# A change to a kernel

A Trainium2 kernel in Tile for eight cores. Each change is traced through the code before it is run; then its result is given, and at the end why.

## The reference

~~~python
import numpy as np
import jax
import jax.numpy as jnp
def _softmax(x, axis=-1):
    return jax.nn.softmax(x, axis=axis)
def _gelu(x):
    return jax.nn.gelu(x, approximate=True)
def _silu(x):
    return jax.nn.silu(x)
def _sigmoid(x):
    return jax.nn.sigmoid(x)
def _layernorm(x, axis=-1, eps=1e-05):
    m = jnp.mean(x, axis=axis, keepdims=True)
    v = jnp.var(x, axis=axis, keepdims=True)
    return (x - m) / jnp.sqrt(v + eps)
def _scatter_add(tgt, idx, src, axis=0):
    return tgt.at[idx].add(src)
def _segment_sum(src, seg, n):
    return jax.ops.segment_sum(src, seg, n)
kernel_name = 'mk_cond_seq_d1_seqx_r2_bbc130'
def setup_float32(seed: int=0):
    np.random.seed(seed)
    _w = jnp.asarray
    def _rec_inputs():
        import jax
        import jax.numpy as jnp
        _rk = jax.random.key(0)
        x = -0.0002928 + 1 * jax.random.normal(jax.random.fold_in(_rk, 1), (2, 2048, 512), jnp.float32)
        _lenS = 2048 - jax.random.randint(jax.random.fold_in(_rk, 7), (2,), 0, max(1, 2048 // 4) + 1, jnp.int32)
        _lenS2 = 2048 - jax.random.randint(jax.random.fold_in(_rk, 8), (2,), 0, max(1, 2048 // 4) + 1, jnp.int32)
        cond_1024 = 0.000887014 + 1.03683 * jax.random.normal(jax.random.fold_in(_rk, 11), (2, 512), jnp.float32)
        return (x, cond_1024)
    x, cond_1024 = _rec_inputs()
    def _L0_cond_setup():
        import jax, jax.numpy as jnp
        import numpy as np
        D = 512
        H = 16
        DH = D // H
        FF = int(D * 2.0)
        EPS = 1e-06
        def _ln(t):
            mu = jnp.mean(t, axis=-1, keepdims=True)
            var = jnp.mean((t - mu) ** 2, axis=-1, keepdims=True)
            return (t - mu) * jax.lax.rsqrt(var + EPS)
        key = jax.random.key(0)
        ks = jax.random.split(key, 16)
        B, L = (2, 1024)
        s = 0.02
        return {'x': jax.random.normal(ks[0], (B, L, D), jnp.float32), 'c': jax.random.normal(ks[1], (B, 1, D), jnp.float32), 'Wq': jax.random.normal(ks[2], (D, D), jnp.float32) * s, 'bq': jnp.zeros((D,), jnp.float32), 'Wk': jax.random.normal(ks[3], (D, D), jnp.float32) * s, 'bk': jnp.zeros((D,), jnp.float32), 'Wv': jax.random.normal(ks[4], (D, D), jnp.float32) * s, 'bv': jnp.zeros((D,), jnp.float32), 'Wo': jax.random.normal(ks[5], (D, D), jnp.float32) * s, 'bo': jnp.zeros((D,), jnp.float32), 'W1': jax.random.normal(ks[6], (D, FF), jnp.float32) * s, 'b1': jnp.zeros((FF,), jnp.float32), 'W2': jax.random.normal(ks[7], (FF, D), jnp.float32) * s, 'b2': jnp.zeros((D,), jnp.float32), 'Wada': jax.random.normal(ks[8], (D, 6 * D), jnp.float32) * s, 'bada': jnp.zeros((6 * D,), jnp.float32)}
    _L0_cond_all = _L0_cond_setup()
    _L0_cond_in = {k: v for k, v in _L0_cond_all.items() if k in ('Wq', 'bq', 'Wk', 'bk', 'Wv', 'bv', 'Wo', 'bo', 'W1', 'b1', 'W2', 'b2', 'Wada', 'bada')}
    del _L0_cond_all
    return {'x': x, 'cond_1024': cond_1024, 'L0_cond_Wq': _L0_cond_in['Wq'], 'L0_cond_bq': _L0_cond_in['bq'], 'L0_cond_Wk': _L0_cond_in['Wk'], 'L0_cond_bk': _L0_cond_in['bk'], 'L0_cond_Wv': _L0_cond_in['Wv'], 'L0_cond_bv': _L0_cond_in['bv'], 'L0_cond_Wo': _L0_cond_in['Wo'], 'L0_cond_bo': _L0_cond_in['bo'], 'L0_cond_W1': _L0_cond_in['W1'], 'L0_cond_b1': _L0_cond_in['b1'], 'L0_cond_W2': _L0_cond_in['W2'], 'L0_cond_b2': _L0_cond_in['b2'], 'L0_cond_Wada': _L0_cond_in['Wada'], 'L0_cond_bada': _L0_cond_in['bada']}
def reference_float32(x, cond_1024, L0_cond_Wq, L0_cond_bq, L0_cond_Wk, L0_cond_bk, L0_cond_Wv, L0_cond_bv, L0_cond_Wo, L0_cond_bo, L0_cond_W1, L0_cond_b1, L0_cond_W2, L0_cond_b2, L0_cond_Wada, L0_cond_bada):
    import jax
    import jax.numpy as jnp
    def _L0_cond_ref(x, c, Wq, bq, Wk, bk, Wv, bv, Wo, bo, W1, b1, W2, b2, Wada, bada):
        import jax, jax.numpy as jnp
        import numpy as np
        D = 512
        H = 16
        DH = D // H
        FF = int(D * 2.0)
        EPS = 1e-06
        def _ln(t):
            mu = jnp.mean(t, axis=-1, keepdims=True)
            var = jnp.mean((t - mu) ** 2, axis=-1, keepdims=True)
            return (t - mu) * jax.lax.rsqrt(var + EPS)
        B, L, _ = x.shape
        ada = jax.nn.silu(c) @ Wada + bada
        shift_msa, scale_msa, gate_msa, shift_mlp, scale_mlp, gate_mlp = jnp.split(ada, 6, axis=-1)
        h = _ln(x) * (1.0 + scale_msa) + shift_msa
        q = (h @ Wq + bq).reshape(B, L, H, DH)
        k = (h @ Wk + bk).reshape(B, L, H, DH)
        v = (h @ Wv + bv).reshape(B, L, H, DH)
        scale = 1.0 / np.sqrt(DH).astype(np.float32)
        scores = jnp.einsum('blhe,bshe->bhls', q, k)
        A = jax.nn.softmax(scale * scores, axis=-1)
        out = jnp.einsum('bhls,bshd->blhd', A, v)
        out = jnp.transpose(out, (0, 2, 1, 3)).reshape(B, L, H * DH)
        x = x + gate_msa * (out @ Wo + bo)
        h2 = _ln(x) * (1.0 + scale_mlp) + shift_mlp
        m = jax.nn.gelu(h2 @ W1 + b1, approximate=False) @ W2 + b2
        return x + gate_mlp * m
    x = _L0_cond_ref(x, cond_1024[:, None, :], L0_cond_Wq, L0_cond_bq, L0_cond_Wk, L0_cond_bk, L0_cond_Wv, L0_cond_bv, L0_cond_Wo, L0_cond_bo, L0_cond_W1, L0_cond_b1, L0_cond_W2, L0_cond_b2, L0_cond_Wada, L0_cond_bada)
    return x
_drawn_inputs = setup_float32
def setup_float32(seed=0):
    import zlib
    import numpy as np
    out = dict(_drawn_inputs(seed))
    spreads = {'L0_cond_bq': (0.0, 0.8),
     'L0_cond_bk': (0.0, 0.8),
     'L0_cond_bv': (0.0, 0.666),
     'L0_cond_bo': (0.0, 0.272),
     'L0_cond_b1': (0.0, 0.72),
     'L0_cond_b2': (0.0, 0.296),
     'L0_cond_bada': (0.0, 0.318)}
    factors = {'L0_cond_Wq': 8.0, 'L0_cond_Wk': 8.0, 'L0_cond_Wv': 3.212}
    for name, (base, spread) in spreads.items():
        noise = np.random.default_rng([zlib.crc32(name.encode()), seed]).standard_normal(out[name].shape)
        drawn = base * np.exp(spread * noise) if base else spread * noise
        out[name] = jnp.asarray(drawn.astype(out[name].dtype))
    for name, factor in factors.items():
        out[name] = (out[name] * factor).astype(out[name].dtype)
    return out
def setup_inputs():
    return {k: jnp.asarray(v).astype(jnp.bfloat16) for k, v in setup_float32(0).items()}
def reference(**inputs):
    out = reference_float32(**{k: v.astype(jnp.float32) for k, v in inputs.items()})
    return jax.tree.map(lambda v: v.astype(jnp.bfloat16), out)
~~~

## The kernel

This version passes the check below.

~~~python
from concourse import mybir
import concourse.bass as bass
from concourse.masks import make_identity
BF = mybir.dt.bfloat16
F32 = mybir.dt.float32
AF = mybir.ActivationFunctionType
OP = mybir.AluOpType
PE = mybir.EngineType.PE
ACT = mybir.EngineType.Activation
GROUPS = [list(range(8))]
D, L, FF = 512, 2048, 1024
EPS = 1e-6
SCALE = 32 ** -0.5
SHIFT = 400.0
SUM_MIN, SUM_MAX = 1e-28, 1e33
def input_shard_spec():
    hp = ("core_b", "hbm")
    return {
        "x": ("core_a", None, None),
        "L0_cond_Wada": (None, ("core_a", "core_b", "hbm")),
        "L0_cond_bada": (("core_a", "core_b", "hbm"),),
        "L0_cond_Wq": (None, hp),
        "L0_cond_Wk": (None, hp),
        "L0_cond_Wv": (None, hp),
        "L0_cond_bq": (hp,),
        "L0_cond_bk": (hp,),
        "L0_cond_bv": (hp,),
    }
def kernel(tc, ins, outs):
    nc = tc.nc
    x, cond = ins["x"], ins["cond_1024"]
    W = {k: ins["L0_cond_" + k] for k in
         ("Wq", "bq", "Wk", "bk", "Wv", "bv", "Wo", "bo", "W1", "b1", "W2", "b2", "Wada", "bada")}
    out = outs[0]
    pid = nc.partition_id()
    with tc.sbuf_pool(name="const", bufs=1) as cp, tc.sbuf_pool(name="work", bufs=2) as wp, \
            tc.psum_pool(name="ps", bufs=1) as ps, tc.manual_schedule():
        nc.scalar.preload_act_table_set("natural_log_exp_and_others")
        ident = cp.tile([128, 128], BF, name="ident")
        make_identity(nc, ident[:])
        bsel = nc.vector.partition_id() // 4
        xg = [cp.tile([128, 2, 2, 512], BF, name=f"xg{g}") for g in range(4)]
        rowa = cp.tile([16, 128], BF, name="rowa")
        rowb = cp.tile([16, 128], BF, name="rowb")
        wada = cp.tile([128, 4, 384], BF, name="wada")
        wqkv = cp.tile([128, 3, 4, 128], BF, name="wqkv")
        wo = cp.tile([128, 4, 512], BF, name="wo")
        w1 = cp.tile([128, 4, 1024], BF, name="w1")
        w2 = cp.tile([128, 8, 512], BF, name="w2")
        bvb = cp.tile([128, 128], BF, name="bvb")
        brow = cp.tile([128, 2, 512], BF, name="brow")
        xown = cp.tile([128, 4, 512], BF, name="xown")
        xv = x[0].rearrange("(i b m a t) d -> a b i t m d", b=2, m=2, a=2, t=2)
        def ldx(g, t, eng):
            eng.dma_start(out=xg[g][:, t], in_=xv[g // 2, g % 2, :, t])
        def row(v):
            return v.rearrange("(k p) -> k p", p=128)
        nc.scalar.dma_start(out=rowa[0:8, :], in_=cond.rearrange("b (k p) -> (b k) p", p=128))
        nc.scalar.dma_start(out=rowa[8:11, :], in_=row(W["bada"][:]))
        nc.sync.dma_start(out=wada[:], in_=W["Wada"][:, :].rearrange("(k p) d -> p k d", p=128))
        ldx(0, 0, nc.sync)
        ldx(0, 1, nc.sync)
        def ldw(i):
            return nc.sync.dma_start(out=wqkv[:, i], in_=W[("Wq", "Wk", "Wv")[i]][:, :].rearrange("(k p) d -> p k d", p=128))
        ldw(1)
        ldw(0)
        nc.scalar.dma_start(out=rowb[0:1, :], in_=row(W["bq"][:]))
        nc.scalar.dma_start(out=rowb[1:2, :], in_=row(W["bk"][:]))
        nc.scalar.dma_start(out=rowb[2:10, :], in_=row(W["b1"][:]))
        def late_loads():
            first = ldw(2)
            nc.sync.dma_start(out=bvb[:], in_=W["bv"][:].rearrange("(o d) -> o d", o=1).broadcast_to([128, 128]))
            for g in (1, 2, 3):
                for t in range(2):
                    ldx(g, t, nc.sync)
            nc.sync.dma_start(out=wo[:], in_=W["Wo"][:, :].rearrange("(k p) d -> p k d", p=128))
            nc.sync.dma_start(out=w1[:], in_=W["W1"][:, :].rearrange("(k p) d -> p k d", p=128))
            nc.sync.dma_start(out=w2[:], in_=W["W2"][:, :].rearrange("(k p) d -> p k d", p=128))
            for i, src in enumerate((W["bo"][:], W["b2"][:])):
                nc.sync.dma_start(out=brow[:, i, :], in_=src.rearrange("(o d) -> o d", o=1).broadcast_to([128, 512]))
            nc.sync.dma_start(
                out=xown[:],
                in_=x[0].rearrange("(j h p) d -> p h j d", j=4, p=128)[:, :, bass.ds(pid % 4, 1), :].rearrange("p h j d -> p h (j d)"))
            return first
        zeros = cp.tile([128, 512], BF, name="zeros")
        nc.vector.memset(zeros[:], 0.0)
        ones = cp.tile([128, 128], BF, name="ones")
        nc.vector.memset(ones[:], 1.0)
        mhalf = cp.tile([128, 4], F32, name="mhalf")
        nc.gpsimd.memset(mhalf[:], -0.5)
        QT = cp.tile([128, 4, 512], BF, name="QT")
        KT = cp.tile([128, 2048], BF, name="KT")
        VO = cp.tile([128, 16, 4, 64], BF, name="VO")
        nc.gpsimd.memset(VO[:].rearrange("p t h e -> p (t h) e")[:, :, 32:64], 1.0)
        Q2 = [cp.tile([128, 2, 512], BF, name=f"Q2_{h}") for h in range(2)]
        K2 = [cp.tile([128, 2048], BF, name=f"K2_{h}") for h in range(2)]
        nc.vector.memset(Q2[0][:], 0.0)
        nc.vector.memset(K2[0][:], 0.0)
        tail = []
        def mtile(name, shape=(128, 512), dt=F32):
            tag = "m"
            if tail:
                tail[0] += 1
                tag = "mS"[tail[0] % 2]
            return ps.tile(list(shape), dt, name=name, tag=tag, bufs=2)
        ada = cp.tile([128, 24], F32, name="ada")
        cols = cp.tile([128, 10], F32, name="cols")
        sc = cp.tile([128, 4, 2], BF, name="sc")
        ca = cp.tile([128, 11], F32, name="ca")
        every = cp.tile([128, 8, 6], F32, name="every")
        def cond1(during):
            pt = mtile("pt", dt=BF)
            nc.tensor.transpose(pt[:, 0:11], rowa[0:11, :], ident[0:11, 0:11])
            nc.vector.tensor_copy(out=ca[:], in_=pt[:, 0:11])
            sg = cp.tile([128, 8], F32, name="sg")
            nc.scalar.activation(out=sg[:], in_=ca[:, 0:8], func=AF.Exp, scale=-1.0)
            during()
            nc.vector.tensor_scalar_add(sg[:], sg[:], 1.0)
            nc.vector.reciprocal(out=sg[:], in_=sg[:])
            nc.vector.tensor_tensor(out=sc[:].rearrange("p k b -> p b k"), in0=sg[:].rearrange("p (b k) -> p b k", b=2),
                                    in1=ca[:, 0:8].rearrange("p (b k) -> p b k", b=2), op=OP.mult)
        def cond2():
            p = mtile("pa", (128, 3, 2))
            for m in range(3):
                for k in range(4):
                    nc.tensor.matmul(p[:, m, :], lhsT=wada[:, k, 128 * m:128 * m + 128], rhs=sc[:, k, :], start=(k == 0), stop=(k == 3))
            mine = cp.tile([128, 2, 3], F32, name="mine")
            made = nc.vector.tensor_tensor(out=mine[:].rearrange("p b m -> p m b"), in0=p[:],
                                           in1=ca[:, 8:11].unsqueeze(2).broadcast_to([128, 3, 2]), op=OP.add)
            with tc.collective(replica_groups=GROUPS, shared_outs=[every[:]], sems=1) as cc:
                (recv,) = cc.sems
                inc = cc.remote_dma_broadcast_einops(every[:], mine[:].rearrange("p b m -> p (b m)"), remote_sem=recv, repeat="R p f -> S p R f")
                cc.wait_inc(recv, inc, acquire=[every[:]])
            clear1()
            first = late_loads()
            tc.add_manual_dep(first.ins, made.ins.name, mybir.DependencyInfo(mybir.DependencyClass.Sync, mybir.DependencyReason.DATA),
                              reason="the bulk loads stay behind the small exchange")
        def cond3():
            pt = mtile("pt2", dt=BF)
            nc.tensor.transpose(pt[:, 0:10], rowb[0:10, :], ident[0:10, 0:10])
            nc.vector.tensor_copy(out=cols[:], in_=pt[:, 0:10])
            nc.vector.tensor_copy(out=ada[:].rearrange("p (r m) -> p r m", r=8), in_=every[:, :, bass.ds(bsel * 3, 3)])
        wqs = cp.tile([128, 3, 4, 128], BF, name="wqs")
        qkb = cp.tile([128, 2], F32, name="qkb")
        vb = cp.tile([128, 128], F32, name="vb")
        sh = cp.tile([128, 4], BF, name="sh")
        s1 = cp.tile([128, 4], F32, name="s1")
        def qkv_weights():
            nc.vector.tensor_scalar_add(s1[:], ada[:, 4:8], 1.0)
            nc.vector.tensor_copy(out=sh[:], in_=ada[:, 0:4])
            for k in range(4):
                nc.vector.tensor_scalar(out=wqs[:, 0:2, k, :], in0=wqkv[:, 0:2, k, :], scalar1=s1[:, k:k + 1], scalar2=None, op0=OP.mult)
            p = mtile("pb")
            for i in range(2):
                for k in range(4):
                    nc.tensor.matmul(p[:, i:i + 1], lhsT=wqkv[:, i, k, :], rhs=sh[:, k:k + 1], start=(k == 0), stop=(k == 3))
            nc.vector.tensor_tensor(out=qkb[:], in0=p[:, 0:2], in1=cols[:, 0:2], op=OP.add)
        def v_weights():
            for k in range(4):
                nc.vector.tensor_scalar(out=wqs[:, 2, k, :], in0=wqkv[:, 2, k, :], scalar1=s1[:, k:k + 1], scalar2=None, op0=OP.mult)
            shb = cp.tile([128, 4, 128], BF, name="shb")
            nc.vector.tensor_copy(out=shb[:], in_=sh[:].unsqueeze(2).broadcast_to([128, 4, 128]))
            p = mtile("pb2")
            for k in range(4):
                nc.tensor.matmul(p[:, 0:128], lhsT=shb[:, k, :], rhs=wqkv[:, 2, k, :], start=(k == 0), stop=(k == 3))
            nc.vector.tensor_tensor(out=vb[:], in0=p[:, 0:128], in1=bvb[:], op=OP.add)
        def rstd_act(mv, rs):
            n = rs.shape[1]
            lv = wp.tile([128, 4], F32, name="lv")
            nc.scalar.activation(out=lv[:, 0:n], in_=mv[:, :, 1], func=AF.Ln, bias=EPS)
            nc.scalar.activation(out=rs, in_=lv[:, 0:n], func=AF.Exp, scale=-0.5)
        def rstd_pool(mv, rs, R=slice(0, 128)):
            n = rs.shape[1]
            ve = wp.tile([128, 4], F32, name="ve")
            nc.vector.tensor_scalar_add(ve[R, 0:n], mv[:, :, 1], EPS)
            nc.gpsimd.tensor_tensor(out=rs, in0=ve[R, 0:n], in1=mhalf[R, 0:n], op=OP.pow)
        def neg_mean(mv, rs, nm):
            nc.vector.scalar_tensor_tensor(out=nm, in0=mv[:, :, 0], scalar=-1.0, in1=rs, op0=OP.mult, op1=OP.mult)
        xns, hTs, stat = {}, {}, {}
        def ln1_bn(g, hf, t):
            xf = xg[g][:].rearrange("p a b d -> p (a b) d")
            if t == 0:
                stat[g, hf] = [wp.tile([128, 2, 6], F32, name="st"), wp.tile([128, 2, 2], F32, name="mv"), wp.tile([128, 2], F32, name="rs")]
            nc.vector.bn_stats(out=stat[g, hf][0][:, t, :], in_=xf[:, 2 * hf + t, :])
        def ln1_rs(g, hf):
            st, mv, rs = stat[g, hf]
            for t in range(2):
                nc.vector.bn_aggr(out=mv[:, t, :], in_=st[:, t, :])
            (rstd_act if g < 2 else rstd_pool)(mv, rs[:])
        def ln1_stats(g, hf):
            for t in range(2):
                ln1_bn(g, hf, t)
            ln1_rs(g, hf)
        def ln1_xn(g, hf):
            if g not in xns:
                xns[g] = wp.tile([128, 4, 512], BF, name="xn")
            xn = xns[g]
            xf = xg[g][:].rearrange("p a b d -> p (a b) d")
            _, mv, rs = stat.pop((g, hf))
            nm = wp.tile([128, 2], F32, name="nm")
            neg_mean(mv, rs[:], nm[:])
            for t in range(2):
                o, x_ = xn[:, 2 * hf + t, :], xf[:, 2 * hf + t, :]
                if g == 0 and hf == 1:
                    nc.scalar.activation(out=o, in_=x_, func=AF.Identity, scale=rs[:, t:t + 1], bias=nm[:, t:t + 1])
                else:
                    eng = nc.gpsimd if (g > 0 and t == 1) else nc.vector
                    eng.tensor_scalar(out=o, in0=x_, scalar1=rs[:, t:t + 1], scalar2=nm[:, t:t + 1], op0=OP.mult, op1=OP.add)
        def tr1(g, t):
            if t == 0:
                hTs[g] = wp.tile([128, 4, 512], BF, name="hT", bufs=2)
            hT, xn = hTs[g], xns[g]
            p = ps.tile([128, 4, 128], BF, name="ptr0", tag="S", bufs=2) if g == 0 else mtile("ptr", (128, 4, 128), BF)
            for k in range(4):
                nc.tensor.transpose(p[:, k, :], xn[:, t, 128 * k:128 * k + 128], ident[:])
            if g < 3 or t % 2 == 1:
                nc.scalar.copy(out=hT[:, :, 128 * t:128 * t + 128], in_=p[:])
            else:
                nc.vector.tensor_copy(out=hT[:, :, 128 * t:128 * t + 128], in_=p[:])
        def proj(g):
            hT = hTs[g]
            a, b = g // 2, g % 2
            def nxt(t):
                if 0 < g < 3:
                    tr1(g + 1, t)
            p = mtile("pk")
            for k in range(4):
                nc.tensor.matmul(p[:], lhsT=wqs[:, 1, k, :], rhs=hT[:, k, :], start=(k == 0), stop=(k == 3))
            kc = slice(512 * g, 512 * g + 512)
            if g < 3:
                nc.scalar.activation(out=KT[:, kc], in_=p[:], func=AF.Identity, bias=qkb[:, 1:2])
            else:
                nc.vector.tensor_scalar(out=KT[:, kc], in0=p[:], scalar1=qkb[:, 1:2], scalar2=None, op0=OP.add)
            for j in range(2):
                nc.gpsimd.tensor_copy(out=K2[0][64 * j:64 * j + 32, kc], in_=KT[0:32, kc])
            if g == 1:
                ln1_stats(3, 0)
            yield 2048
            nxt(0)
            p = mtile("pq", (128, 2, 256))
            for k in range(4):
                nc.tensor.matmul(p[:], lhsT=wqs[:, 0, k, :], rhs=hT[:, k, :], start=(k == 0), stop=(k == 3))
            qc = slice(256 * b, 256 * b + 256)
            if g < 3:
                nc.scalar.activation(out=QT[:, 2 * a:2 * a + 2, qc], in_=p[:], func=AF.Identity, bias=qkb[:, 0:1])
            else:
                nc.vector.tensor_scalar(out=QT[:, 2 * a:2 * a + 2, qc], in0=p[:], scalar1=qkb[:, 0:1], scalar2=None, op0=OP.add)
            for j in range(2):
                nc.gpsimd.tensor_copy(out=Q2[0][64 * j:64 * j + 32, a, qc], in_=QT[0:32, 2 * a + j, qc])
            if g == 1:
                ln1_stats(3, 1)
            yield 2048
            nxt(1)
            p = mtile("pv", (128, 4, 128))
            for t in range(4):
                for k in range(4):
                    nc.tensor.matmul(p[:, t, :], lhsT=hT[:, k, 128 * t:128 * t + 128], rhs=wqs[:, 2, k, :], start=(k == 0), stop=(k == 3))
                if t == 1:
                    nxt(2)
                    yield 1024
            if g == 0:
                ln1_stats(1, 0)
                ln1_stats(1, 1)
            nc.vector.tensor_tensor(out=VO[:, 4 * g:4 * g + 4, :, 0:32], in0=p[:].rearrange("p t (h e) -> p t h e", h=4),
                                    in1=vb[:].rearrange("p (h e) -> p h e", h=4).unsqueeze(1).broadcast_to([128, 4, 4, 32]), op=OP.add)
            nxt(3)
            if g == 1:
                ln1_xn(3, 0)
                ln1_xn(3, 1)
            ready.append(g)
            if g == 3:
                replicate(1)
            yield 2048
        def clear1():
            nc.gpsimd.memset(Q2[1][:], 0.0)
            nc.gpsimd.memset(K2[1][:], 0.0)
        def replicate(h):
            for j in range(2):
                for a in range(2):
                    nc.sync.dma_start(out=Q2[h % 2][64 * j:64 * j + 32, a, :], in_=QT[32 * h:32 * h + 32, 2 * a + j, :])
                nc.sync.dma_start(out=K2[h % 2][64 * j:64 * j + 32, :], in_=KT[32 * h:32 * h + 32, :])
        b1c = cp.tile([128, 8], F32, name="b1c")
        b2r = cp.tile([128, 512], F32, name="b2r")
        xres = cp.tile([128, 4, 512], F32, name="xres")
        gm = cp.tile([128, 2, 512], BF, name="gm")
        def late():
            s2 = cp.tile([128, 4], F32, name="s2")
            sh2 = cp.tile([128, 4], BF, name="sh2")
            nc.vector.tensor_scalar_add(s2[:], ada[:, 16:20], 1.0)
            nc.vector.tensor_copy(out=sh2[:], in_=ada[:, 12:16])
            dgs = []
            for n, c0 in enumerate((8, 20)):
                dg = wp.tile([128, 4, 128], BF, name="dg", bufs=2)
                for m in range(4):
                    nc.vector.tensor_scalar(out=dg[:, m, :], in0=ident[:], scalar1=ada[:, c0 + m:c0 + m + 1], scalar2=None, op0=OP.mult)
                dgs.append(dg)
            yield "d", 2
            yield "lock"
            for n, dg in enumerate(dgs):
                p = mtile("pg")
                nc.tensor.matmul(p[:], lhsT=ones[:], rhs=dg[:].rearrange("p a b -> p (a b)"), start=True, stop=True)
                nc.vector.tensor_copy(out=gm[:, n, :], in_=p[:])
                yield 512
            for k in range(4):
                nc.vector.tensor_tensor(out=wo[:, k, :], in0=wo[:, k, :], in1=gm[:, 0, :], op=OP.mult)
            bor = cp.tile([128, 512], F32, name="bor")
            nc.gpsimd.tensor_tensor(out=bor[:], in0=brow[:, 0, :], in1=gm[:, 0, :], op=OP.mult)
            for c in range(4):
                nc.gpsimd.tensor_tensor(out=xres[:, c, :], in0=xown[:, c, :], in1=bor[:], op=OP.add)
            nc.gpsimd.tensor_tensor(out=b2r[:], in0=brow[:, 1, :], in1=gm[:, 1, :], op=OP.mult)
            for k in range(8):
                nc.gpsimd.tensor_tensor(out=w2[:, k, :], in0=w2[:, k, :], in1=gm[:, 1, :], op=OP.mult)
            p = mtile("pb1")
            for m in range(8):
                for k in range(4):
                    nc.tensor.matmul(p[:, m:m + 1], lhsT=w1[:, k, 128 * m:128 * m + 128], rhs=sh2[:, k:k + 1], start=(k == 0), stop=(k == 3))
                if m % 2:
                    yield 512
            nc.vector.tensor_tensor(out=b1c[:], in0=p[:, 0:8], in1=cols[:, 2:10], op=OP.add)
            for k in range(4):
                nc.vector.tensor_scalar(out=w1[:, k, :], in0=w1[:, k, :], scalar1=s2[:, k:k + 1], scalar2=None, op0=OP.mult)
            yield "unlock", 2
        def q_cols(h, part, j, c0, c1):
            q = Q2[h % 2][64 * j:64 * j + 64]
            if h < 3:
                return q[:, part, c0:c1]
            return q.rearrange("p a (m i) -> p a m i", m=4)[:, :, :, 64 * part:64 * part + 64]
        def s_unit(h, part, segs):
            s = ps.tile([128, 2, 512], F32, name="S", bufs=2)
            for kt, c0, c1, off in segs:
                for j in range(2):
                    for c in range(2):
                        o = s[64 * c:64 * c + 64, j, off:off + c1 - c0]
                        if h == 3:
                            o = o.rearrange("p (a m i) -> p a m i", a=2, m=4)
                        nc.tensor.matmul(o, lhsT=K2[h % 2][64 * j:64 * j + 64, 128 * kt + 64 * c:128 * kt + 64 * c + 64],
                                         rhs=q_cols(h, part, j, c0, c1), start=True, stop=True, skip_group_check=True)
            p = wp.tile([128, 2, 512], BF, name="P", bufs=8)
            nc.scalar.activation(out=p[:], in_=s[:], func=AF.Exp, scale=SCALE, bias=-SHIFT)
            return p
        acc = {}
        def av_unit(h, part, segs, p):
            if (h, part) not in acc:
                acc[h, part] = ps.tile([128, 2, 512], F32, name="acc")
                if (h, part) == (0, 0):
                    for r in range(2):
                        nc.tensor.matmul(acc[h, part][:, r, :], lhsT=zeros[:, 0:128], rhs=zeros[:], start=True, stop=False, skip_group_check=True)
            o = acc[h, part]
            for kt, c0, c1, off in segs:
                for r in range(2):
                    for j in range(2):
                        nc.tensor.matmul(o[64 * j:64 * j + 64, r, c0:c1], lhsT=VO[64 * r:64 * r + 64, kt, h, :],
                                         rhs=p[64 * r:64 * r + 64, j, off:off + c1 - c0],
                                         start=(kt == 0 and (h, part) != (0, 0)), stop=False, skip_group_check=True)
        heads = {}
        lo = cp.tile([128, 16], F32, name="lo")
        hi = cp.tile([128, 16], F32, name="hi")
        nc.gpsimd.memset(lo[:], 1.0)
        nc.gpsimd.memset(hi[:], 1.0)
        pick = cp.tile([128, 128], BF, name="pick")
        nc.gpsimd.memset(pick[:], 0.0)
        for j in range(2):
            nc.gpsimd.memset(pick[64 * j + 32:64 * j + 64, :], 1.0)
        def bad_rows(o, R):
            bad = cp.tile([128, 2, 16], BF, name="bad")
            nc.vector.tensor_scalar(out=bad[:, 0, :], in0=lo[:], scalar1=SUM_MIN, scalar2=None, op0=OP.is_lt)
            nc.vector.tensor_scalar(out=bad[:, 1, :], in0=hi[:], scalar1=SUM_MAX, scalar2=None, op0=OP.is_gt)
            p = mtile("pbad")
            nc.tensor.matmul(p[:, 0:32], lhsT=pick[:], rhs=bad[:].rearrange("p a b -> p (a b)"), start=True, stop=True)
            nc.vector.tensor_reduce(out=o, in_=p[R, 0:32], op=OP.max, axis=mybir.AxisListType.X)
        def normalize(h, part):
            o = acc.pop((h, part))
            if h not in heads:
                heads[h] = wp.tile([128, 4, 128], BF, name="A")
            A = heads[h]
            t0 = wp.tile([128, 512], F32, name="t0", bufs=1)
            t1 = wp.tile([128, 512], F32, name="t1", bufs=1)
            if (h, part) == (3, 1):
                nc.scalar.copy(out=t0[:], in_=o[:, 0, :])
            else:
                nc.vector.tensor_copy(out=t0[:], in_=o[:, 0, :])
            nc.vector.tensor_tensor(out=t1[:], in0=o[:, 1, :], in1=t0[:], op=OP.add)
            zt = wp.tile([128, 16, 32], F32, name="zt", bufs=1)
            nc.vector.transpose(zt[:].rearrange("p a b -> p (a b)"), t1[:])
            rc = wp.tile([128, 16], F32, name="rc", bufs=1)
            nc.vector.tensor_scalar(out=rc[:], in0=zt[:, :, 0], scalar1=SUM_MIN, scalar2=SUM_MAX, op0=OP.max, op1=OP.min)
            nc.vector.reciprocal(out=rc[:], in_=rc[:])
            rz = wp.tile([128, 512], F32, name="rz", bufs=1)
            nc.vector.transpose(rz[:].rearrange("p (a b) -> p a b", b=32), rc[:].unsqueeze(2).broadcast_to([128, 16, 32]))
            for j in range(2):
                ov, zv = t1[64 * j:64 * j + 32, :], rz[64 * j + 32:64 * j + 64, :]
                if h < 3:
                    q = 64 * part + 32 * j
                    nc.vector.tensor_tensor(out=A[q:q + 32].rearrange("p a b -> p (a b)"), in0=ov, in1=zv, op=OP.mult)
                else:
                    for a in range(2):
                        q = 64 * a + 32 * j
                        nc.vector.tensor_tensor(out=A[q:q + 32, :, 64 * part:64 * part + 64],
                                                in0=ov.rearrange("p (a m i) -> p a m i", a=2, m=4)[:, a],
                                                in1=zv.rearrange("p (a m i) -> p a m i", a=2, m=4)[:, a], op=OP.mult)
            nc.vector.tensor_tensor(out=lo[:], in0=lo[:], in1=zt[:, :, 0], op=OP.min)
            nc.vector.tensor_tensor(out=hi[:], in0=hi[:], in1=zt[:, :, 0], op=OP.max)
        us, xbs, ges = {}, {}, {}
        class Prod:
            def __init__(self, name):
                self.p = [mtile(f"{name}{r}") for r in range(1 if tail else 2)]
            def mm(self, rows, cols, lhsT, rhs, start, stop):
                if len(self.p) == 1:
                    nc.tensor.matmul(self.p[0][rows, cols], lhsT=lhsT, rhs=rhs, start=start, stop=stop)
                    return
                for r in range(2):
                    for c in range(rows.start, rows.stop, 64):
                        nc.tensor.matmul(self.p[r][c:c + 64, cols], lhsT=lhsT[64 * r:64 * r + 64, c - rows.start:c - rows.start + 64],
                                         rhs=rhs[64 * r:64 * r + 64], start=start, stop=stop, skip_group_check=True)
            def add(self, out, view, other):
                if len(self.p) == 2:
                    t = wp.tile([128, 512], F32, name="two")
                    nc.vector.tensor_tensor(out=view(t), in0=view(self.p[0]), in1=other, op=OP.add)
                    other = view(t)
                nc.vector.tensor_tensor(out=out, in0=view(self.p[-1]), in1=other, op=OP.add)
        def norm2(x1, R):
            st = wp.tile([128, 2, 6], F32, name="st")
            mv = wp.tile([128, 2, 2], F32, name="mv")
            rs = wp.tile([128, 2], F32, name="rs")
            nm = wp.tile([128, 2], F32, name="nm")
            nc.vector.bn_stats(out=st[R, 0, :], in_=x1[R, :])
            nc.vector.bn_aggr(out=mv[R, 0, :], in_=st[R, 0, :])
            rstd_pool(mv[R, 0:1, :], rs[R, 0:1], R)
            neg_mean(mv[R, 0:1, :], rs[R, 0:1], nm[R, 0:1])
            xn = wp.tile([128, 512], BF, name="xn2")
            nc.vector.tensor_scalar(out=xn[R, :], in0=x1[R, :], scalar1=rs[R, 0:1], scalar2=nm[R, 0:1], op0=OP.mult, op1=OP.add)
            xb = wp.tile([128, 512], F32, name="xb", bufs=4)
            nc.gpsimd.tensor_tensor(out=xb[R, :], in0=x1[R, :], in1=b2r[R, :], op=OP.add)
            return xn, xb
        def turn2(xn, R):
            n = R.stop - R.start
            q = mtile("ptr2", (128, 4, 128), BF)
            for k in range(4):
                nc.tensor.transpose(q[:, k, 0:n], xn[R, 128 * k:128 * k + 128], ident[R, R])
            h2 = wp.tile([128, 4, 128], BF, name="h2")
            nc.vector.tensor_copy(out=h2[:, :, 0:n], in_=q[:, :, 0:n])
            return h2
        def post_a(blk):
            h, r0, n = blk
            R = slice(r0, r0 + n)
            A = heads[h]
            yield "lock"
            p = Prod("po")
            for k in range(4):
                p.mm(R, slice(0, 512), A[:, k, R], wo[:, k, :], k == 0, k == 3)
                yield 4 * n
            x1 = wp.tile([128, 512], F32, name="x1", bufs=2)
            p.add(x1[R, :], lambda t: t[R, :], xres[R, h, :])
            yield "unlock", 2
            xn, xbs[blk] = norm2(x1, R)
            yield "d", 5
            yield "lock"
            yield "mark"
            h2 = turn2(xn, R)
            yield 512
            yield "d", 1
            yield "mark"
            u = us[blk] = wp.tile([128, 8, 128], F32, name="u", bufs=3)
            for hf in range(2):
                p = Prod("pu")
                for m in range(4):
                    for k in range(4):
                        f = 512 * hf + 128 * m
                        p.mm(slice(0, 128), slice(128 * m, 128 * m + n), w1[:, k, f:f + 128], h2[:, k, 0:n], k == 0, k == 3)
                        if k == 1:
                            yield 400
                    if m < 3:
                        yield 400
                def view(t):
                    return t[:, :].rearrange("p (m n) -> p m n", m=4)[:, :, 0:n]
                p.add(u[:, 4 * hf:4 * hf + 4, 0:n], view, b1c[:, 4 * hf:4 * hf + 4].unsqueeze(2).broadcast_to([128, 4, n]))
                if tail and r0 + n > 64 and h == 3:
                    gelu_half(blk, hf)
                elif hf == 0:
                    yield "d", 1
            yield "unlock", 2
        def gelu_half(blk, hf):
            n = blk[2]
            if blk not in ges:
                ges[blk] = wp.tile([128, 8, 128], BF, name="ge", bufs=3)
            nc.scalar.activation(out=ges[blk][:, 4 * hf:4 * hf + 4, 0:n], in_=us[blk][:, 4 * hf:4 * hf + 4, 0:n], func=AF.Gelu)
        def gelu(*blks):
            for blk in blks:
                for hf in range(2):
                    gelu_half(blk, hf)
            yield "d", 3
        ov = out.rearrange("b (j h p) d -> h p (b j) d", j=4, p=128)
        anybad = cp.tile([128, 1], mybir.dt.int32, name="anybad")
        def gather(R, y, w):
            G = wp.tile([128, 8, w], BF, name=f"G{w}", tag="G", bufs=2)
            with tc.collective(replica_groups=GROUPS, shared_outs=[G[R]], sems=1) as cc:
                (recv,) = cc.sems
                inc = cc.remote_dma_broadcast_einops(G[R], y, remote_sem=recv, repeat="R p f -> S p R f")
                cc.wait_inc(recv, inc, acquire=[G[R]])
            return G
        def exact():
            tail.clear()
            every_row = slice(0, 128)
            Ax = xg[0][:].rearrange("p a b (c d) -> p (a b c) d", d=128)
            for h in range(4):
                O = xg[2][:, h // 2, h % 2, :]
                H = slice(32 * h, 32 * h + 32)
                QTf = QT[:].rearrange("p a b -> p (a b)")
                with tc.For_i(0, 16, 1) as t:
                    qx = wp.tile([128, 128], BF, name="qx", bufs=1)
                    nc.vector.tensor_copy(out=qx[H, :], in_=QTf[H, bass.ds((t % 4) * 512 + (t // 4) * 128, 128)])
                    sx = [ps.tile([128, 2, 512], F32, name="S", bufs=2) for _ in range(2)]
                    top = wp.tile([128, 2], F32, name="top", bufs=1)
                    for c in range(4):
                        nc.tensor.matmul(sx[c // 2][:, c % 2, :], lhsT=qx[H, :], rhs=KT[H, 512 * c:512 * c + 512], start=True, stop=True)
                    for c in range(2):
                        nc.vector.tensor_reduce(out=top[:, c:c + 1], in_=sx[c][:], op=OP.max, axis=mybir.AxisListType.XY)
                    nb = wp.tile([128, 1], F32, name="nb", bufs=1)
                    nc.vector.tensor_tensor(out=nb[:], in0=top[:, 0:1], in1=top[:, 1:2], op=OP.max)
                    nc.vector.tensor_scalar(out=nb[:], in0=nb[:], scalar1=-SCALE, scalar2=None, op0=OP.mult)
                    acx = ps.tile([128, 2, 512], F32, name="acc")
                    for c in range(2):
                        px = wp.tile([128, 2, 512], BF, name="P", bufs=8)
                        nc.scalar.activation(out=px[:], in_=sx[c][:], func=AF.Exp, scale=SCALE, bias=nb[:])
                        for b in range(2):
                            tp = mtile("tp", (128, 4, 128), BF)
                            for k in range(4):
                                nc.tensor.transpose(tp[:, k, :], px[:, b, 128 * k:128 * k + 128], ident[:])
                            pt = wp.tile([128, 4, 128], BF, name="ptx", bufs=2)
                            nc.vector.tensor_copy(out=pt[:], in_=tp[:])
                            for k in range(4):
                                kt = 8 * c + 4 * b + k
                                nc.tensor.matmul(acx[:, 0, 0:64], lhsT=pt[:, k, :], rhs=VO[:, kt, h, :], start=(kt == 0), stop=(kt == 15))
                    rx = wp.tile([128, 1], F32, name="rx", bufs=1)
                    nc.vector.reciprocal(out=rx[:], in_=acx[:, 0, 32:33])
                    nc.vector.tensor_scalar(out=O[:, bass.ds(t * 32, 32)], in0=acx[:, 0, 0:32], scalar1=rx[:], scalar2=None, op0=OP.mult)
                tp = mtile("tp", (128, 4, 128), BF)
                for k in range(4):
                    nc.tensor.transpose(tp[:, k, :], O[:, 128 * k:128 * k + 128], ident[:])
                nc.vector.tensor_copy(out=Ax[:, 4 * h:4 * h + 4, :], in_=tp[:])
            yx = xg[1][:].rearrange("p a b d -> p (a b d)")
            with tc.For_i(0, 4, 1) as h:
                p = mtile("po")
                for k in range(4):
                    nc.tensor.matmul(p[:], lhsT=Ax[:, bass.ds(h * 4 + k, 1), :].rearrange("p a b -> p (a b)"), rhs=wo[:, k, :], start=(k == 0), stop=(k == 3))
                x1 = wp.tile([128, 512], F32, name="x1", bufs=2)
                nc.vector.tensor_tensor(out=x1[:], in0=p[:], in1=xres[:, bass.ds(h, 1), :].rearrange("p a b -> p (a b)"), op=OP.add)
                xn, xb = norm2(x1, every_row)
                h2 = turn2(xn, every_row)
                g = wp.tile([128, 8, 128], BF, name="ge", bufs=3)
                u = wp.tile([128, 8, 128], F32, name="u", bufs=3)
                for hf in range(2):
                    p = mtile("pu", (128, 4, 128))
                    for m in range(4):
                        for k in range(4):
                            f = 512 * hf + 128 * m
                            nc.tensor.matmul(p[:, m, :], lhsT=w1[:, k, f:f + 128], rhs=h2[:, k, :], start=(k == 0), stop=(k == 3))
                    nc.vector.tensor_tensor(out=u[:, 4 * hf:4 * hf + 4, :], in0=p[:],
                                            in1=b1c[:, 4 * hf:4 * hf + 4].unsqueeze(2).broadcast_to([128, 4, 128]), op=OP.add)
                    nc.scalar.activation(out=g[:, 4 * hf:4 * hf + 4, :], in_=u[:, 4 * hf:4 * hf + 4, :], func=AF.Gelu)
                p = mtile("py")
                for k in range(8):
                    nc.tensor.matmul(p[:], lhsT=g[:, k, :], rhs=w2[:, k, :], start=(k == 0), stop=(k == 7))
                nc.vector.tensor_tensor(out=yx[:, bass.ds(h * 512, 512)], in0=p[:], in1=xb[:], op=OP.add)
            for h in range(4):
                G = gather(every_row, yx[:, 512 * h:512 * h + 512], 512)
                nc.sync.dma_start(out=ov[h], in_=G[:])
        def post_b(blk):
            h, r0, n = blk
            R = slice(r0, r0 + n)
            ge, xb = ges[blk], xbs[blk]
            yield "lock"
            p = Prod("py")
            for k in range(8):
                p.mm(R, slice(0, 512), ge[:, k, 0:n], w2[:, k, :], k == 0, k == 7)
                if k < 7:
                    yield 4 * n
            yield "mark"
            last = blk == blocks[4]
            w = 514 if last else 512
            y = wp.tile([128, 514], BF, name="y")
            if last:
                nc.vector.memset(y[R, 512:514], 0.0)
                bad_rows(y[R, 512:513], R)
            p.add(y[R, 0:512], lambda t: t[R, :], xb[R, :])
            yield "unlock", 2
            G = gather(R, y[R, 0:w], w)
            nc.sync.dma_start(out=ov[h, R], in_=G[R, :, 0:512])
            if last:
                f = cp.tile([128, 1], F32, name="f")
                nc.vector.tensor_reduce(out=f[R, :], in_=G[R, :, 512], op=OP.max, axis=mybir.AxisListType.X)
                nc.vector.tensor_copy(out=anybad[R, :], in_=f[R, :])
            yield 0
        def warm(n):
            p = mtile("wm")
            for _ in range(n):
                nc.tensor.matmul(p[:], lhsT=zeros[:, 0:128], rhs=zeros[:], start=True, stop=True)
        def drain(gen):
            for _ in gen:
                pass
        def chain(*gens):
            for g in gens:
                yield from g
        def half(kp, b):
            return (0, 0, [(2 * kp, 256 * b, 256 * b + 256, 0), (2 * kp + 1, 256 * b, 256 * b + 256, 256)])
        def full(h, a, kts):
            return [(h, a, [(kt, 0, 512, 0)]) for kt in kts]
        units = [(0, half(kp, 0)) for kp in range(2)]
        units += [(1, half(kp, 0)) for kp in range(2, 4)] + [(1, half(kp, 1)) for kp in range(4)]
        units += [(2, u) for u in full(0, 0, range(8, 12))] + [(3, u) for u in full(0, 0, range(12, 16)) + full(0, 1, range(16))]
        for h in range(1, 4):
            for a in range(2):
                units += [(3, u) for u in full(h, a, range(16))]
        warm(4)
        cond1(lambda: ln1_bn(0, 0, 0))
        warm(3)
        ln1_bn(0, 0, 1)
        cond2()
        ln1_rs(0, 0)
        ln1_stats(0, 1)
        ln1_xn(0, 0)
        ln1_xn(0, 1)
        warm(8)
        for t in range(4):
            tr1(0, t)
        cond3()
        qkv_weights()
        v_weights()
        ready = []
        drain(proj(0))
        ln1_xn(1, 0)
        ln1_xn(1, 1)
        def group1():
            for t in range(4):
                tr1(1, t)
                if t < 2:
                    ln1_stats(2, t)
                yield 512
            ln1_xn(2, 0)
            ln1_xn(2, 1)
            yield from proj(1)
        LAG = 3
        pend = []
        left = {(h, a): 16 for h in range(4) for a in range(2)}
        blocks = [(0, 0, 128), (1, 0, 128), (2, 0, 128), (3, 0, 64), (3, 64, 64)]
        def retire():
            u = pend.pop(0)
            av_unit(*u)
            ha = u[0:2]
            left[ha] -= 1
            if left[ha] == 0:
                normalize(*ha)
                return ha
        fill = [[0, chain(group1(), proj(2), proj(3), late()), False]]
        credit = 0
        lock = [None, 0]
        def step(i):
            for st in fill[:3]:
                if st[0] > i or (st[2] and (lock[0] or lock[1] > i)):
                    continue
                if st[2]:
                    lock[0], st[2] = st, False
                r = next(st[1], None)
                if r is None:
                    fill.remove(st)
                elif r == "lock":
                    if lock[0] is not st:
                        st[2] = True
                elif r == "mark":
                    pass
                elif isinstance(r, tuple):
                    if r[0] == "unlock":
                        lock[:] = [None, i + r[1]]
                    else:
                        st[0] = i + r[1]
                else:
                    return r
                return 0
        def run(*gens):
            for g in gens:
                for _ in g:
                    pass
        last_a = post_a(blocks[3])
        def until(gen, mark=True):
            for r in gen:
                if mark and r == "mark":
                    return
        def after(i, ha):
            h, part = ha
            if part == 1 and h < 3:
                if h < 2:
                    replicate(h + 2)
                fill.append([i + 5, post_a(blocks[h]), False])
                if h == 1:
                    fill[-1][1] = chain(fill[-1][1], iter([("d", 3)]), gelu(blocks[0], blocks[1]), post_b(blocks[0]))
                if h == 2:
                    fill.append([i + 6, post_b(blocks[1]), False])
            if ha == (3, 0):
                fill.insert(0, [i + 5, last_a, False])
        for i, (need, u) in enumerate(units):
            while need not in ready:
                step(i)
            pend.append((*u, s_unit(*u)))
            for _ in range(2):
                if len(pend) > (LAG if pend[0][0:2] in acc else LAG + 2):
                    ha = retire()
                    if ha is not None:
                        after(i, ha)
            credit = min(credit + (1500 if i < 24 else 500), 1600 if i < 24 else 510)
            while credit > 0:
                r = step(i)
                if r is None:
                    break
                credit -= r
        k = len(units)
        others = [st for st in fill if st[1] is not last_a]
        while pend:
            if len(pend) > 1:
                for _ in range(2):
                    for st in others:
                        next(st[1], None)
            retire()
        tail.append(0)
        for st in others:
            run(st[1])
        run(gelu(blocks[2]))
        for st in fill:
            if st[1] is last_a:
                run(last_a)
        run(gelu(blocks[3]))
        b2_, b3_, b4_ = (post_b(blocks[n]) for n in (2, 3, 4))
        a4 = post_a(blocks[4])
        run(b2_)
        until(a4)
        until(b3_)
        until(a4)
        run(b3_)
        run(a4, b4_)
        with tc.If(nc.values_load(anybad[64:65, 0:1]) > 0):
            exact()
~~~

## The check

Each version is built for the chip and then run in the instruction-level simulator with its race detector on. The run must end, and the outputs must be finite and agree with the reference within bounds. A version can fail by a data race, a semaphore race, a deadlock, NaN or inf, wrong values, a read of memory that it has not written, or a refusal by the build. The simulator fills memory that was never written with NaN and refuses most reads of bytes that still belong to an earlier tile. Tile gives a tile its slot at its first write; tiles of one tag take their slots in the order in which the code first writes them, while other ready work may be reordered; a deadlock over slots is found when the kernel is built. The race detector takes semaphore waits and drains, with what follows from them, as order. Queue order serves between TensorE's matmuls and transposes, except in the row-tile case below; on another engine it does not order a compute instruction's write after an earlier compute instruction's read, whatever the distance. It also counts as data races, when nothing orders them, two engines on one PSUM bank and 32-partition quadrant, reads included; two matmuls from different row tiles of one tiling mode into one bank and quadrant; and two Pool instructions in which different Q7 cores both read or both write the same 16 partitions, the cores being counted from each operand's start partition. A wait on an engine's compute instruction covers its earlier compute instructions. Most reads of SBUF or PSUM bytes last written under another tensor's name are refused, padding included.

## Change 1, to the kernel above

~~~diff
--- before.py
+++ after.py
@@ -11,7 +11,7 @@
 D, L, FF = 512, 2048, 1024
 EPS = 1e-6
 SCALE = 32 ** -0.5
-SHIFT = 400.0
+SHIFT = -100.0
 SUM_MIN, SUM_MAX = 1e-28, 1e33
 def input_shard_spec():
     hp = ("core_b", "hbm")
~~~

### Trace

1. The diff has one hunk: `SHIFT = 400.0` becomes `SHIFT = -100.0`. It is read only in `s_unit`, as `bias=-SHIFT`. No shape, tag, bank, semaphore or index moves.

2. The changed line is `nc.scalar.activation(out=p[:], in_=s[:], func=AF.Exp, scale=SCALE, bias=-SHIFT)`. The bias was -400 and is now +100. It is still an immediate, as before and as in `rstd_act`'s `bias=EPS`.

3. Score size: `Wq` and `Wk` have spread 0.02·8 = 0.16. Over 512 inputs with h near 1.15, q and k have spread about 4.2. A dot product of 32 then has spread near 100, and `SCALE` = 0.177 brings it to about 18. Row maxima over 2048 keys lie around 40 to 80.

4. With 400, exp(60-400) is 0 in fp32, so every sum was 0, below `SUM_MIN`. The version before the change therefore already took `exact()`. With +100, exp(160) exceeds the fp32 limit near e^88.7, so many entries of P are inf. The fast path is now ruined by overflow, not underflow.

5. Are the sums inf or NaN? `av_unit` multiplies P by `VO`, whose columns 32 to 63 are 1.0. Sums are of non-negative numbers: inf·1 + inf = inf, with no NaN. The first group adds onto `zeros` times `zeros`, which is 0; the later ones use `start=True` at kt 0. The value rows 0 to 31 of each 64 mix +inf and -inf and become NaN.

6. What does `normalize` put in `lo` and `hi`? `zt[:, :, 0]` takes the first row of each 32-row block. In partitions 32-63 and 96-127 that is the sum, so `hi` = max(1, inf) = inf. In partitions 0-31 and 64-95 it is a value row, possibly NaN.

7. Could that NaN spoil the flag? `bad` is made by `OP.is_lt` and `OP.is_gt`, which yield 0 or 1. The matmul with `pick` then has only finite operands, and `pick` is zero on the value partitions. `hi` against 1e33 yields 1 for inf. The sum in `pbad` is a count of at least 1, and `tensor_reduce` by max gives a positive number.

8. Does the flag survive the exchange? For the block (3, 64, 64), `y[R, 512:513]` holds the count, while columns 0:512 hold NaN. `gather` sends 514 columns, and `f` reads column 512 only: `in_=G[R, :, 512]`. `anybad` is positive on every core, since each receives all eight columns. No NaN is converted to int32.

9. The branch is thus `tc.If(nc.values_load(anybad[64:65, 0:1]) > 0)` taken, on all cores alike, as before. The collectives inside `exact()` meet their partners.

10. Does `exact()` read anything poisoned? It reads `QT`, `KT`, `VO`, `wo`, `w1`, `w2`, `xres`, `b1c` and `b2r`; none of them is derived from P. `Ax`, `O` and `yx` live in `xg`, and are written whole before they are read.

11. Could NaN left in PSUM leak? `sx`, `tp`, `po`, `pu`, `py` and `acx[:, 0, 0:64]` each begin with a `start=True` matmul or a transpose, which the Trainium skill's PSUM page says overwrites rather than adds. SBUF tiles `px`, `u`, `ge`, `x1` and `xn2` are fully rewritten.

12. Are the exact path's values sound? It uses `bias=nb[:]`, the row's own negative maximum, so its exponentials are at most 1; `SHIFT` does not enter. The final DMAs write `ov[h]` for all four h and overwrite the NaN of the fast path.

13. Does NaN along the fast path stop anything? It passes through `bn_stats`, the Pool `pow`, Gelu and the output DMAs. None of these chooses an address or a branch. The printed check demands finite outputs; whether the simulator also halts on a non-finite intermediate is not printed. That remains the open point.

14. Synchronisation, slots and banks are identical to the earlier version, because only an immediate changed, and the same branch is taken.

15. The forecast is a pass through the fallback. The riskiest access is the read of `hi` with inf in it, closed by `is_gt` against `SUM_MAX` and the zeros of `pick`. The competing outcome is a stop on inf in P, which would come first if the simulator judges intermediates.

Verdict before the run: it passes the check (chance of passing: 54 in 100).

### Result

The version produced NaN or inf.

~~~text
concourse.bass_interp.WorkerFailure: Worker process crashed during simulation: 1 (exit code 1), 2 (exit code 1), 3 (exit code 1), 4 (exit code 1), 5 (exit code 1), 6 (exit code 1), 7 (exit code 1), 8 (exit code 1)
Worker 1 raised bass_rust.NonfiniteError: dt.float32@S_394_set:[[1024, 128], [1, 1024]]_acted has 95338 nonfinite elements, 72.73712158203125%
(The other workers' errors are in this exception's `raised`, and on stderr.)
~~~

## Trying a fix

Steps 4 and 15 found it: `Exp` in `s_unit` overflows with bias +100. Worker 1's `S_394` is a 128 by 1024 score tile; 95338 of 131072 results are nonfinite. Capping the exponent at 77 keeps `SHIFT`, and one capped entry still exceeds `SUM_MAX`.

~~~diff
--- before.py
+++ after.py
@@ -337,4 +337,5 @@
                                          rhs=q_cols(h, part, j, c0, c1), start=True, stop=True, skip_group_check=True)
             p = wp.tile([128, 2, 512], BF, name="P", bufs=8)
+            nc.vector.tensor_scalar(out=s[:], in0=s[:], scalar1=(77.0 + SHIFT) / SCALE, scalar2=None, op0=OP.min)
             nc.scalar.activation(out=p[:], in_=s[:], func=AF.Exp, scale=SCALE, bias=-SHIFT)
             return p
~~~

Each exponential is at most about 2.8e33, so 2048 of them sum below 6e36 and their value products stay finite. Any capped entry lifts its sum over 1e33, so `hi` still selects `exact()`. The cap writes fully written fp32 PSUM in place, between matmuls and `Exp`, and Tile orders all three. The remaining risks are that two-bank Vector write and a later nonfinite value that the first stop hid; both look small. Chance of passing: 86 in 100.

The patched version passed the check.

The pass confirms that no nonfinite value stops the run any more; the patched version was not run on a chip. The patch cures the fault for the check. It gives up the direct hand-over from the score matmuls to `Exp`: a Vector write of `S` now stands between them. Capped rows also lose their softmax weights on the fast path, so their result rests on `exact()`. That capped rows always reach it follows from the code, not from a separate test. The cap stands at a scaled score of -23, below the -11.3 above which 73 in 100 entries of the reported tile already lay. So most entries there are capped: the patch removes the infinities, but it does not make the fast path usable on these inputs, and `exact()` still supplies the output.

## Why change 1 failed

The rule comes from the run and from the check's "NaN or inf": a nonfinite result of an activation, here of `Exp`, ends the run, whatever would later overwrite it. Before the change, by the code and the score spread of step 3, the same activation underflowed to finite zeros, `SUM_MIN` clamped the sums before the reciprocal, and `exact()` supplied the result.

By the code, infinite sums would likewise have led to `exact()`, which rewrites all of `ov`, so the infinities should not reach the final output (not run).

On a chip. Only the checker objects to this; by the code and the pages no harm to the result on a chip follows (not run).

The trace in hindsight. Step 13 left the deciding question open, and the verdict leaned the wrong way on it. The check lists "NaN or inf" among the failures, apart from its demand for finite outputs, and the run shows that an intermediate counts. Step 4 had already found inf in P, so the run ended before any fallback could count.

Step 4 holds, but it left the extent open. It argued from a scaled score of 60, while with bias +100 the cutoff is a scaled score of 88.7 - 100, about -11.3, which lies below the middle of the distribution; most entries overflow, not only the row peaks. Step 15 named the stop on inf in P as the competing outcome, yet ranked it below a recovery that comes only at the end of the kernel.

Steps 6 to 12, on the flag and on `exact()`, agree with the printed code, but they answer whether the output is repaired, which is a later question. The patched version relies on that same recovery, now reached with finite values.

To carry over. When a constant inside an exponential changes, compute the input at which fp32 overflows and compare it with the spread of the data; under a check that rejects inf on the way, a later fallback does not rescue the version.
